# Transformer layer: windowed latent attention with sinks and ternary-weight feed-forward

A Trainium2 kernel in raw Bass, and a series of changes to it. Each change is traced through the code, then its result is given.

The kernel handles four batches in a software pipeline: `schedule` emits `body` for passes -2 and -1, a `Fori` over passes 0 and 1, and passes 2 and 3, where `rows`, `front` and `back` select the row statistics, the projections and scores, and the softmax, values and feed-forward stages. Pass -1, the first with `front`, also finishes preparing the weights, including the ternary feed-forward matrices. PE writes three two-bank PSUM tensors `ring` and the single banks `acc` and `aux`; ACT copies or exponentiates them into fp16 high halves, and DVE subtracts to get the low halves of the copies. Every engine has its own instruction stream, and only hand-written semaphores order them: a `stage` holds a count per pass, and `wait` turns pass and step into a threshold.

## The inputs

The reference program's inputs, by name, type and shape:

~~~text
L0_attn_x: float32 [4, 256, 256]
L0_attn_Wq: float32 [256, 256]
L0_attn_Wkv_down: float32 [64, 256]
L0_attn_Wk_up: float32 [256, 64]
L0_attn_Wv_up: float32 [256, 64]
L0_attn_Wo: float32 [256, 256]
L0_ffn_w_fc: float32 [1024, 256]
L0_ffn_w_proj: float32 [256, 1024]
~~~

## The kernel

This version passes the check below. Parts that the changes do not touch are left out, as marked.

~~~python
import concourse.bass as bass
from concourse import mybir
from contextlib import ExitStack
B, T, C, L, H, F = 4, 256, 256, 64, 16, 1024
HD = C // H
P = 128
WINDOW, SINK = 64, 4
TT_ = T // P
CC = C // P
FC = F // P
G = 4
NT = H // G
BLK = 64
VW = HD + 1
QB = 128.0
LN_EPS, FFN_EPS = 1e-5, 1e-6
BIAS_ROWS = BLK + 2 * H + SINK
MASKED = -(2.0 ** 100)
NORM = 2.0 ** 8
KV_SCALE = 2.0 ** -6
LEAST = 2.0 ** -32
def layer_kernel(nc, x, wq, wkv, wku, wvu, wo, wfc, wproj, c_idf, c_idh, c_idb, c_mask0, c_mask1,
                 c_msink, c_bias, c_mov, c_rowlo, c_gmask, c_vsmask, c_vsones, out):
    fp32 = mybir.dt.float32
    bf16, fp16 = mybir.dt.bfloat16, mybir.dt.float16
    ALU = mybir.AluOpType
    ACT = mybir.ActivationFunctionType
    AX = mybir.AxisListType
    ctx = ExitStack()
    with ctx:
        def sb(name, shape, dt):
            return ctx.enter_context(nc.sbuf_tensor(name, shape, dt))
        def sem(name):
            return ctx.enter_context(nc.semaphore(name))
# ... lines 35 to 103 left out
        Q = sb("Q", [P, NT, T], fp16)
        KH = sb("KH", [P, NT, T], fp16)
        KL = sb("KL", [P, NT, T], fp16)
        BDH = sb("BDH", [P, NT, P], fp16)
        BDL = sb("BDL", [P, NT, P], fp16)
        VH = sb("VH", [P, 3, H, VW], fp16)
        VL = sb("VL", [P, 3, H, VW], fp16)
        vs32 = sb("vs32", [H * SINK, H, HD], fp32)
        VSH = sb("VSH", [H * SINK, H, VW], fp16)
        VSL = sb("VSL", [H * SINK, H, VW], fp16)
# ... lines 114 to 118 left out
        EH = sb("EH", [P, G, NT, T], fp16)
        EL = sb("EL", [P, G, NT, T], fp16)
        ES32 = sb("ES32", [H * SINK, T], fp32)
        ESH = sb("ESH", [H * SINK, T], fp16)
        ESL = sb("ESL", [H * SINK, T], fp16)
# ... lines 124 to 145 left out
        ring = [ctx.enter_context(nc.psum_tensor(f"ring{i}", [P, 2, 512], fp32)) for i in range(3)]
        aux = ctx.enter_context(nc.psum_tensor("aux", [P, 512], fp32))
        acc = ctx.enter_context(nc.psum_tensor("acc", [P, 512], fp32))
        ps_wq, ps_wku, ps_wvu = ring[0][:, 0, :], ring[0][0:L, 1, 0:C], ring[0][0:L, 1, C:2 * C]
        ps_wkv, ps_wo = ring[1][:, 0, 0:CC * L], ring[1][:, 1, :]
        def stage(name, per):
            return sem(name), per, 0
        primed = []
        def primed_stage(name, per):
            primed.append(sem(name))
            return primed[-1], per, 1
        ld_id = sem("ld_id"); ld_const = sem("ld_const"); ld_wf = sem("ld_wf"); ld_wp = sem("ld_wp")
        ld_w = [sem(f"ld_w{n}") for n in ("q", "kv", "ku", "vu", "o")]
        ld_x = stage("ld_x", 16); ld_res = stage("ld_res", 16); st_out = primed_stage("st_out", 16)
        memsets = sem("memsets")
        N_SET = 8
        N_CONST = 16 * 11
        passed = sem("passed")
        w_tr = sem("w_tr"); w_ev = sem("w_ev"); w_lo = sem("w_lo"); w_sq = sem("w_sq"); w_sqtot = sem("w_sqtot")
        bounds = sem("bounds"); roots = sem("roots"); scales = sem("scales"); undo = sem("undo")
        w_abs = sem("w_abs"); w_tot = sem("w_tot"); means = sem("means"); w_thr = sem("w_thr"); w_neg = sem("w_neg"); w_tern = sem("w_tern")
        dve_pro = sem("dve_pro"); pool_pro = sem("pool_pro")
        tr_x = stage("tr_x", 1); mm_lat = stage("mm_lat", 1); mm_q = stage("mm_q", 1)
        mm_k = stage("mm_k", 1); mm_v = stage("mm_v", 1)
        xh_ok = stage("xh_ok", 1); xl_ok = stage("xl_ok", 1); th_ok = stage("th_ok", 1); tl_ok = stage("tl_ok", 1)
        lath_ok = stage("lath_ok", 2); latl_ok = stage("latl_ok", 2); qh_ok = stage("qh_ok", 1); q_ok = stage("q_ok", 1)
        kh_ok = stage("kh_ok", 1); kl_ok = stage("kl_ok", 1); bd_ok = stage("bd_ok", 2)
        vh_ok = stage("vh_ok", 1); v_ok = stage("v_ok", 1); vs_ok = stage("vs_ok", 3)
        var1 = stage("var1", TT_); rstd1 = stage("rstd1", 1); xn_ok = stage("xn_ok", TT_)
        nmx_ok = stage("nmx_ok", 1); cx_ok = stage("cx_ok", TT_); gx_ok = stage("gx_ok", TT_); gxq_ok = stage("gxq_ok", 1); tx_ok = stage("tx_ok", TT_); a1_ok = stage("a1_ok", 1)
# ... lines 176 to 185 left out
        DF, DB = 7, 10
        dve_f = stage("dve_f", DF); dve_b = stage("dve_b", DB)
        def wait(eng, st, b, k=None):
            s, per, start = st
            v = b * per + (per if k is None else k) + start
            if not isinstance(v, int) or v > start:
                eng.wait_ge(s, v)
        def wait_before(eng, st, b):
            wait(eng, st, b, 0)
# ... lines 195 to 200 left out
        USES = (
# ... lines 202 to 209 left out
        NU = len(USES)
        assert NU % 3 == 0
        AT = {(n, i): u for u, (n, i, _) in enumerate(USES)}
# ... lines 213 to 238 left out
        def hidden_slot(i, front):
            return ring[AT[("t2T", i)] % 3] if front else ring[AT[("p2", 1 + i)] % 3]
        def ffn_bank(front):
            return acc if front else ring[AT[("p2", 3)] % 3][:, 0, :]
        def schedule(eng, body):
            body(-2, False, False, True)
            body(-1, False, True, True)
            with eng.Fori(0, B - 2) as b:
                body(b, True, True, True)
            body(B - 2, True, True, False)
            body(B - 1, True, False, False)
# ... lines 250 to 263 left out
            def body(b, back, front, rows):
                if back:
                    wait_before(sp, xa_ok, b)
                    sp.dma_start(xres[:], x_v[b]).then_inc(ld_res[0], 16)
                    wait(sp, o_ok, b)
                    sp.dma_start(out_v[b], ob[:]).then_inc(st_out[0], 16)
# ... lines 270 to 359 left out
        def _(act):
# ... lines 361 to 384 left out
            def body(b, back, front, rows):
                f = b + 1
                def exponentials(r):
                    gp, tp = divmod(r, 2)
                    at = (slice(None), slice(2 * gp, 2 * gp + 2), slice(2 * tp, 2 * tp + 2))
                    src = ring[AT[("p2", r)] % 3]
                    wait(act, s2, b, r + 1)
                    if r == 0:
                        wait_before(act, el_ok, b)
                    nc.scalar.activation(E32[:, r], src[:], ACT.Exp, scale=un[:, 0:1]).then_inc(ex[0], 1)
                    nc.scalar.activation(EH[at].rearrange("p g t q -> p g (t q)"), src[:], ACT.Exp, scale=un[:, 0:1]).then_inc(exh[0], 1)
                if back and rows:
                    wait(act, xn_ok, b + 1)
# ... lines 398 to 406 left out
                if front:
                    wait(act, tr_x, f)
                    src = ring[AT[("f_tr", 0)] % 3]
                    if back:
                        wait(act, mm_q, b)
                    nc.scalar.activation(xhT[:], src[:, 0, :].rearrange("p (c t) -> p c t", c=CC), ACT.Copy).then_inc(xh_ok[0], 1)
                    if back:
                        wait(act, fc, b)
                    nc.scalar.activation(thT[:], src[:, 1, :].rearrange("p (c t) -> p c t", c=CC), ACT.Copy).then_inc(th_ok[0], 1)
                    if not back:
                        up_weights()
                if back:
                    wait(act, s2s, b)
                    wait_before(act, pv, b)
                    for e in (ES32, ESH):
                        nc.scalar.activation(e[:], aux[0:H * SINK, 0:T], ACT.Exp, scale=un[0:H * SINK, 0:1]).then_inc(exs[0], 1)
                    for r in range(3):
                        exponentials(r)
                if front:
                    wait(act, mm_lat, f)
                    if back:
                        wait(act, mm_v, b)
                    nc.scalar.activation(latH[:], aux[0:L, 0:T], ACT.Copy).then_inc(lath_ok[0], 1)
                    nc.scalar.activation(latSH[:], aux[0:L, 0:SINK].unsqueeze(1).to_broadcast([L, H, SINK]),
                                         ACT.Copy).then_inc(lath_ok[0], 1)
                    if not back:
                        weights()
                if back:
                    exponentials(3)
                if front:
# ... lines 437 to 439 left out
                    nc.scalar.activation(qh[:], ring[AT[("f_q", 0)] % 3][:].rearrange("p a n -> p (a n)"), ACT.Copy).then_inc(qh_ok[0], 1)
                    wait(act, mm_k, f)
                    if back:
                        wait(act, s2s, b)
                    nc.scalar.activation(KH[:].rearrange("p t n -> p (t n)"), ring[AT[("f_k", 0)] % 3][:].rearrange("p a n -> p (a n)"),
                                         ACT.Copy, scale=KV_SCALE).then_inc(kh_ok[0], 1)
                def hidden_high(i):
                    wait(act, tr_h, b, i + 1)
                    if i == 0:
                        wait_before(act, pr, b)
                    nc.scalar.activation(t2h[:, i].rearrange("p k n -> p (k n)"), hidden_slot(i, front)[:].rearrange("p a n -> p (a n)"),
                                         ACT.Copy).then_inc(t2h_ok[0], 1)
                if back:
                    hidden_high(0)
# ... lines 454 to 470 left out
                def transposed_high():
                    wait(act, tr_y, b)
                    wait_before(act, mm_wo, b)
                    nc.scalar.activation(yhT[:], aux[:].rearrange("p (c t) -> p c t", c=CC), ACT.Copy).then_inc(yh_ok[0], 1)
                def ffn_scaled(i):
                    wait(act, pr, b, i + 1)
                    wait(act, a2_ok, b, i + 1)
                    if i == 0:
                        wait_before(act, xa_ok, b)
                    nc.scalar.activation(ffn[:, i, :], ffn_bank(front)[:, i * C:(i + 1) * C], ACT.Copy, scale=a2[:, i:i + 1]).then_inc(ffn_ok[0], 1)
                if back and front:
                    transposed_high()
                    wait(act, pr, b)
                    ffn_scaled(0)
                    ffn_scaled(1)
                elif back:
                    wait(act, pr, b)
                    ffn_scaled(0)
                    ffn_scaled(1)
# ... lines 490 to 495 left out
                        nc.scalar.activation(txs[:, i, :], cx[:, i, :], ACT.Copy, scale=gxq[:, i:i + 1]).then_inc(tx_ok[0], 1)
                if back and front:
                    wait(act, mm_wo, b)
                    wait_before(act, o_ok, b)
                    nc.scalar.activation(att[:], aux[:].rearrange("p (i c) -> p i c", i=TT_), ACT.Copy, scale=un[:, 1:2]).then_inc(att_ok[0], 1)
            def weights():
                act.wait_ge(undo, 1)
                act.wait_ge(ld_wf, 16)
                for c in range(FC):
                    nc.scalar.activation(tern[:, 0, c * C:(c + 1) * C], wfc_r[:, c, :], ACT.Abs,
                                         accum_out=wsum[:, 0, c:c + 1]).then_inc(w_abs, 1)
            def weights_transposed():
                for c, src in enumerate((acc[:], aux[:])):
                    act.wait_ge(w_tr, 4 + c)
                    nc.scalar.activation(fcT[:, c, :], src.bitcast(fp16), ACT.Copy).then_inc(w_ev, 1)
                for j, src in enumerate((acc[:], aux[:])):
                    act.wait_ge(w_tr, 6 + j)
                    nc.scalar.activation(prT[:, 4 * j:4 * j + 4, :], src.bitcast(fp16).rearrange("p (k c) -> p k c", k=4),
                                         ACT.Copy).then_inc(w_ev, 1)
            schedule(act, body)
        @block.vector
        def _(dve):
            def flat(t):
                return t.rearrange("p a n -> p (a n)")
            pro = [0]
            def did_pro(ins):
                pro[0] += 1
                ins.then_inc(dve_pro, 1)
            def settle_pro():
                dve.wait_ge(dve_pro, pro[0])
            def squared_norms():
                dve.wait_ge(w_sqtot, 1)
                nc.vector.tensor_scalar(sq[:], acc[:, 0:10].rearrange("p (a c) -> p a c", a=5)[:, :, 0], LEAST, None, ALU.max).then_inc(bounds, 1)
            def scale_factors():
                dve.wait_ge(roots, 1)
                nc.vector.tensor_scalar(sc[:], rsq[:], NORM, None, ALU.mult).then_inc(scales, 1)
                did_pro(nc.vector.tensor_scalar(rr[:, 0:1], root[:, 0:1], root[:, 2:3], 1.0 / (NORM ** 2 * HD ** 0.5), ALU.mult, ALU.mult))
                did_pro(nc.vector.tensor_scalar(rr[:, 1:2], root[:, 4:5], root[:, 3:4], NORM ** -2, ALU.mult, ALU.mult))
                settle_pro()
                nc.vector.tensor_scalar(un[:], rr[:], root[:, 1:2], 1.0 / (NORM * KV_SCALE), ALU.mult, ALU.mult).then_inc(undo, 1)
            def weight_low_halves(up):
                def low(ev, k, lo, src, hi):
# ... lines 538 to 550 left out
            def weights():
                dve.wait_ge(w_tot, 1)
                did_pro(nc.vector.tensor_reduce(out=gam[:], in_=acc[:, 0:2 * FC].rearrange("p (a c) -> p a c", a=2), axis=AX.X, op=ALU.add))
                settle_pro()
                nc.vector.tensor_scalar(gam128[:], gam[:], 1.0 / (F * C * QB), None, ALU.mult).then_inc(means, 1)
                did_pro(nc.vector.tensor_scalar(thr[:], gam[:], 1.0 / (F * C), FFN_EPS, ALU.mult, ALU.add))
                settle_pro()
                nc.vector.tensor_scalar(nthr[:], thr[:], -0.5, None, ALU.mult).then_inc(w_thr, 1)
                nc.vector.tensor_scalar(thr[:], thr[:], 0.5, None, ALU.mult).then_inc(w_thr, 1)
            def weight_sums():
                dve.wait_ge(ld_wp, 16)
                nc.vector.tensor_reduce(out=wsum[:, 1, :], in_=flat(wpr_r).rearrange("p (a k) -> p a k", k=C), axis=AX.X, op=ALU.add,
                                        apply_absolute_value=True).then_inc(w_abs, 1)
            def ternary(n):
                w = flat((wfc_r, wpr_r)[n])
                if n == 0:
                    did_pro(nc.vector.tensor_scalar(neg_t[:, n], w, nthr[:, n:n + 1], None, ALU.is_lt))
                    settle_pro()
                    dve.wait_ge(w_thr, 2)
                else:
                    dve.wait_ge(w_neg, 1)
                nc.vector.scalar_tensor_tensor(out=tern[:, n], in0=w, scalar=thr[:, n:n + 1], in1=neg_t[:, n],
                                               op0=ALU.is_gt, op1=ALU.subtract).then_inc(w_tern, 1)
            def body(b, back, front, rows):
                f = b + 1
                steps = {"f": 0, "b": 0}
                def did(ins, w):
                    steps[w] += 1
                    ins.then_inc((dve_f if w == "f" else dve_b)[0], 1)
                def settle(w, how=wait):
                    how(dve, dve_f if w == "f" else dve_b, b + 2 if w == "f" else b, steps[w])
                def maxima(r):
                    wait(dve, s1, f, r + 1)
                    src = ring[AT[("f_p1", r)] % 3]
                    if r < 2:
                        nc.vector.tensor_reduce(out=mx[:, 0, 8 * r:8 * r + 8], in_=src[:].rearrange("p a (t k) -> p (a t) k", t=NT),
                                                axis=AX.X, op=ALU.max).then_inc(red1[0], 1)
                    else:
                        gp, tp = divmod(r - 2, 2)
                        o = mx[:, 1, :].rearrange("p (g t) -> p g t", g=G)[:, 2 * gp:2 * gp + 2, 2 * tp:2 * tp + 2]
                        nc.vector.tensor_reduce(out=o, in_=src[:, :, 0:2 * (T - BLK)].rearrange("p a (t k) -> p a t k", t=2),
                                                axis=AX.X, op=ALU.max).then_inc(red1[0], 1)
# ... lines 593 to 600 left out
                def row_norm():
                    wait(dve, rstd1, n)
                    wait(dve, var1, n)
                    if front:
                        wait(dve, tr_x, b + 1)
                    for i in range(TT_):
                        nc.vector.tensor_scalar(xn[:, i, :], xin[:, i, :], mv1[:, i, 0:1], rs1[:, i:i + 1],
                                                ALU.subtract, ALU.mult).then_inc(xn_ok[0], 1)
                    wait(dve, xn_ok, n)
                    for i in range(TT_):
                        did(nc.vector.bn_stats(st2[:, i, :], xn[:, i, :]), "f")
                    settle("f", wait_apart)
                    for i in range(TT_):
                        did(nc.vector.bn_aggr(mv2[:, i, :], st2[:, i, :]), "f")
                    settle("f")
                    nc.vector.tensor_scalar(nmx[:], mv2[:, :, 0], -1.0, None, ALU.mult).then_inc(nmx_ok[0], 1)
                def row_scale():
                    if back:
                        wait(dve, cx_ok, n)
                    else:
                        for i in range(TT_):
                            nc.vector.tensor_scalar(cx[:, i, :], xn[:, i, :], mv2[:, i, 0:1], None, ALU.subtract).then_inc(cx_ok[0], 1)
                        wait(dve, cx_ok, n)
                    if front:
                        wait(dve, pool_f, b + 1)
                    for i in range(TT_):
                        nc.vector.tensor_reduce(out=gx[:, i:i + 1], in_=cx[:, i, :], axis=AX.X, op=ALU.max,
                                                apply_absolute_value=True).then_inc(gx_ok[0], 1)
                    wait(dve, gx_ok, n)
                    did(nc.vector.reciprocal(gxr[:], gx[:]), "f")
                    settle("f")
                    nc.vector.tensor_scalar(gxq[:], gxr[:], QB, None, ALU.mult).then_inc(gxq_ok[0], 1)
                    if not back:
                        wait(dve, gxq_ok, n)
                        for i in range(TT_):
                            nc.vector.tensor_scalar(txs[:, i, :], cx[:, i, :], gxq[:, i:i + 1], None, ALU.mult).then_inc(tx_ok[0], 1)
                if back:
                    wait(dve, mT, b)
                    wait_before(dve, s2s, b)
                    nc.vector.tensor_copy(mov[BLK:BLK + 2 * H, :], aux[BLK:BLK + 2 * H, 0:T // 2].bitcast(bf16)).then_inc(mT_ok[0], 1)
                if not (back or front):
                    row_stats()
# ... lines 643 to 647 left out
                def hidden_centred(i):
                    wait(dve, gelu, b, i + 1)
                    for j in range(2):
                        did(nc.vector.bn_stats(sth[:, i, j, :], gl[:, i, 512 * j:512 * j + 512]), "b")
                    settle("b", wait_apart)
                    did(nc.vector.bn_aggr(mvh[:, i, :], flat(sth[:, i])), "b")
                    settle("b")
                    nc.vector.tensor_scalar(ch[:, i, :], gl[:, i, :], mvh[:, i, 0:1], None, ALU.subtract).then_inc(ch_ok[0], 1)
                def latents_low():
                    wait(dve, mm_lat, f)
                    wait(dve, lath_ok, f)
                    nc.vector.tensor_tensor(latL[:], aux[0:L, 0:T], latH[:], ALU.subtract).then_inc(latl_ok[0], 1)
                    nc.vector.tensor_tensor(latSL[:], aux[0:L, 0:SINK].unsqueeze(1).to_broadcast([L, H, SINK]), latSH[:], ALU.subtract).then_inc(latl_ok[0], 1)
                def hidden_scaled(i):
                    wait(dve, ch_ok, b, i + 1)
                    if i == 0:
                        wait_before(dve, a2_ok, b)
                    nc.vector.tensor_reduce(out=gh[:, i:i + 1], in_=ch[:, i, :], axis=AX.X, op=ALU.max,
                                            apply_absolute_value=True).then_inc(gh_ok[0], 1)
                    wait(dve, gh_ok, b, i + 1)
                    did(nc.vector.reciprocal(ghr[:, i:i + 1], gh[:, i:i + 1]), "b")
                    if i == 1 and front:
                        latents_low()
                    settle("b")
                    nc.vector.tensor_scalar(t2s[:, i, :], ch[:, i, :], ghr[:, i:i + 1], QB, ALU.mult, ALU.mult).then_inc(t2[0], 1)
                def hidden_low(i):
                    wait(dve, t2h_ok, b, i + 1)
                    nc.vector.tensor_tensor(t2l[:, i].rearrange("p k n -> p (k n)"), hidden_slot(i, front)[:].rearrange("p a n -> p (a n)"),
                                            t2h[:, i].rearrange("p k n -> p (k n)"), ALU.subtract).then_inc(t2l_ok[0], 1)
                if back:
                    hidden_centred(0)
                if front:
                    wait(dve, tr_x, f)
                    src = ring[AT[("f_tr", 0)] % 3]
                    wait(dve, xh_ok, f)
                    nc.vector.tensor_tensor(xlT[:], src[:, 0, :].rearrange("p (c t) -> p c t", c=CC), xhT[:], ALU.subtract).then_inc(xl_ok[0], 1)
                    wait(dve, th_ok, f)
                    nc.vector.tensor_tensor(tlT[:], src[:, 1, :].rearrange("p (c t) -> p c t", c=CC), thT[:], ALU.subtract).then_inc(tl_ok[0], 1)
                if front and not back:
                    weight_low_halves(up=True)
                if back:
                    hidden_scaled(0)
                if rows and (front or back):
                    row_stats()
                if front and not back:
                    weight_sums()
                if back:
                    hidden_centred(1)
                    hidden_scaled(1)
                if front and not back:
                    latents_low()
                if rows and (front or back):
                    row_norm()
                if front and not back:
                    weights()
                if front:
                    wait(dve, qh_ok, f)
                    if not back:
                        dve.wait_ge(ld_const, N_CONST)
                        dve.wait_ge(memsets, N_SET)
                    nc.vector.scalar_tensor_tensor(out=flat(Q), in0=qh[:], scalar=rowlo[:, 0:1],
# ... lines 709 to 711 left out
                    nc.vector.scalar_tensor_tensor(out=flat(KL), in0=ring[AT[("f_k", 0)] % 3][:].rearrange("p a n -> p (a n)"), scalar=KV_SCALE,
                                                   in1=flat(KH), op0=ALU.mult, op1=ALU.subtract).then_inc(kl_ok[0], 1)
                    wait(dve, kl_ok, f)
                    for d, s in ((BDH, KH), (BDL, KL)):
                        o = flat(d).rearrange("p (t n) -> p t n", t=NT)
                        o = bass.AP(o.tensor, o.offset, [o.ap[0], [P + SINK, NT], [NT * SINK, G], [1, SINK]])
                        nc.vector.tensor_tensor(o, s[:, :, 0:SINK].unsqueeze(2).to_broadcast([P, NT, G, SINK]),
                                                gmask[:].unsqueeze(1).unsqueeze(3).to_broadcast([P, NT, G, SINK]), ALU.mult).then_inc(bd_ok[0], 1)
                    if not back:
                        ternary(0)
# ... lines 722 to 725 left out
                if back:
                    for i in range(TT_):
# ... lines 728 to 733 left out
                        nc.vector.tensor_tensor(y[:, i, :].rearrange("p (h d) -> p h d", h=H), o[:, :, 0:HD],
                                                rden[:, i, :].unsqueeze(2).to_broadcast([P, H, HD]), ALU.mult).then_inc(y_ok[0], 1)
                if back and front:
                    hidden_low(1)
                if front:
                    wait(dve, vh_ok, f)
                    nc.vector.scalar_tensor_tensor(out=VL[:, :, :, 0:HD], in0=ring[AT[("f_v", 0)] % 3][:].rearrange("p a n -> p (a n)")[:, 0:3 * C]
                                                   .rearrange("p (j h d) -> p j h d", j=3, h=H), scalar=KV_SCALE, in1=VH[:, :, :, 0:HD],
                                                   op0=ALU.mult, op1=ALU.subtract).then_inc(v_ok[0], 1)
                    wait(dve, mm_v, f)
                    nc.vector.scalar_tensor_tensor(out=vs32[:], in0=ring[AT[("f_v", 0)] % 3][0:H * SINK, 1, C:2 * C].rearrange("p (h d) -> p h d", h=H), scalar=KV_SCALE,
                                                   in1=vsmask[:].unsqueeze(2).to_broadcast([H * SINK, H, HD]), op0=ALU.mult, op1=ALU.mult).then_inc(vs_ok[0], 1)
                if back:
                    wait(dve, yh_ok, b)
                    wait_before(dve, mm_wo, b)
                    nc.vector.tensor_tensor(ylT[:], aux[:].rearrange("p (c t) -> p c t", c=CC), yhT[:], ALU.subtract).then_inc(yl_ok[0], 1)
                if rows and back:
                    row_scale()
                if front:
                    for r in range(6):
                        if not back and r == 3:
                            ternary(1)
                        if not back and r == 5:
                            row_scale()
                        maxima(r)
                    nc.vector.tensor_reduce(out=flat(smx), in_=ring[AT[("f_p1", 5)] % 3][:, 0, 512 - TT_ * H * SINK:512].rearrange("p (h s) -> p h s", s=SINK),
                                            axis=AX.X, op=ALU.max).then_inc(red1s[0], 1)
                    wait(dve, red1, f)
                    wait(dve, red1s, f)
                    nc.vector.tensor_tensor(flat(mm), flat(mx), flat(smx), ALU.max).then_inc(mm_ok[0], 1)
# ... lines 764 to 768 left out
                    nc.vector.scalar_tensor_tensor(out=mhl[:, :, 1, :], in0=mm[:], scalar=-1.0, in1=mhl[:, :, 0, :],
                                                   op0=ALU.mult, op1=ALU.subtract).then_inc(m_ok[0], 1)
                if back and not front:
                    wait(dve, mm_wo, b)
                    wait(dve, xa_ok, b)
                    wait_before(dve, st_out, b)
                    nc.vector.scalar_tensor_tensor(out=ob[:], in0=aux[:].rearrange("p (i c) -> p i c", i=TT_), scalar=un[:, 1:2],
                                                   in1=xff[:], op0=ALU.mult, op1=ALU.add).then_inc(o_ok[0], 1)
                assert not rows or steps["f"] == DF, steps
                assert not back or steps["b"] == DB, steps
            schedule(dve, body)
        @block.tensor
        def _(pe):
            def flat(t):
                return t.rearrange("p a n -> p (a n)")
            pe.wait_ge(ld_id, 16)
            pe.wait_ge(ld_w[0], 16)
            for c in range(CC):
                for r in range(CC):
                    last = nc.tensor.transpose(ps_wq[:, c * C + r * P:c * C + (r + 1) * P], wq_r[:, r, c * P:(c + 1) * P], idf[:])
            last.then_inc(w_tr, 1)
            pe.wait_ge(ld_w[1], 16)
            for c in range(CC):
                nc.tensor.transpose(ps_wkv[:, c * L:(c + 1) * L], wkv_r[:, c * P:(c + 1) * P], idf[0:L, 0:L])
            for n, (w, dst) in enumerate(((wku_r, ps_wku), (wvu_r, ps_wvu))):
                pe.wait_ge(ld_w[2 + n], 16)
                for r in range(CC):
                    last = nc.tensor.transpose(dst[:, r * P:(r + 1) * P], w[:, r, :], idf[:])
            last.then_inc(w_tr, 1)
            pe.wait_ge(ld_w[4], 16)
            for c in range(CC):
                for r in range(CC):
                    last = nc.tensor.transpose(ps_wo[:, c * C + r * P:c * C + (r + 1) * P], wo_r[:, r, c * P:(c + 1) * P], idf[:])
            last.then_inc(w_tr, 1)
            pe.wait_ge(w_sq, 5)
            nc.tensor.matmul(acc[:, 0:10], ones[:], flat(wsq), start=True, stop=True).then_inc(w_sqtot, 1)
            N_EV, N_LO = 6, 9
            HALVES = ((0, 0), (0, 1), (1, 0))
            def weight_totals():
                pe.wait_ge(w_abs, FC + 1)
                pe.wait_ge(bounds, 1)
                nc.tensor.matmul(acc[:, 0:2 * FC], ones[:], flat(wsum), start=True, stop=True).then_inc(w_tot, 1)
            def first_ternary():
                pe.wait_ge(w_tern, 1)
                pe.wait_ge(means, 1)
                wait(pe, latl_ok, 0)
                for c, dst in enumerate((acc[:], aux[:])):
                    for k in range(FC):
                        last = nc.tensor.transpose(dst.bitcast(fp16)[:, k * P:(k + 1) * P],
                                                   tern[:, 0, k * C + c * P:k * C + (c + 1) * P], idh[:])
                    last.then_inc(w_tr, 1)
            def second_ternary():
                pe.wait_ge(w_tern, 2)
                for j, dst in enumerate((acc[:], aux[:])):
                    pe.wait_ge(w_ev, N_EV + 1 + j)
                    for k in range(4):
                        for c in range(CC):
                            last = nc.tensor.transpose(dst.bitcast(fp16)[:, k * C + c * P:k * C + (c + 1) * P],
                                                       tern[:, 1, c * F + (4 * j + k) * P:c * F + (4 * j + k + 1) * P], idh[:])
                    last.then_inc(w_tr, 1)
            def body(b, back, front, rows):
                f = b + 1
                def slot(name, i=0):
                    return take(pe, name, i, b, back, front)
                def fc_tile(i):
                    if i == 0:
                        wait(pe, th_ok, b); wait(pe, tl_ok, b)
# ... lines 836 to 849 left out
                def window_scores(r):
                    if r == 0:
                        if not back:
                            pe.wait_ge(ld_const, N_CONST)
                        wait(pe, q_ok, f)
                        wait(pe, kh_ok, f)
                    s = slot("f_p1", r)
                    q0, k0, heads, mask = (0, 0, range(NT), mask0) if r < 2 else (P, BLK, range(2 * (r % 2), 2 * (r % 2) + 2), mask1)
                    n, gp = mask.shape[1], (r if r < 2 else (r - 2) // 2)
                    for a in range(2):
                        nc.tensor.matmul(s[:, a, 0:n * len(heads)].rearrange("p (t k) -> p t k", t=len(heads)), idb[:],
                                         mask[:].unsqueeze(1).to_broadcast([P, len(heads), n]), start=True, stop=False, skip_group_check=True)
                    for j, t in enumerate(heads):
                        for a in range(2):
                            g = 32 * (2 * gp + a)
                            last = nc.tensor.matmul(s[:, a, n * j:n * j + n], Q[g:g + 32, t, q0:q0 + P], KH[g:g + 32, t, k0:k0 + n],
                                                    start=False, stop=True, skip_group_check=True)
                    if r == 5:
                        last = sink_scores(s[:, 0, 512 - TT_ * H * SINK:512])
                    last.then_inc(s1[0], 1)
# ... lines 870 to 946 left out
                def k_products():
                    wait(pe, lath_ok, f)
                    wait(pe, latl_ok, f)
                    if not back:
                        pe.wait_ge(w_lo, N_LO)
                    s = slot("f_k")
                    for t in range(NT):
                        for n, (l_half, w_half) in enumerate(HALVES):
                            last = nc.tensor.matmul(s[:, t // 2, (t % 2) * T:(t % 2 + 1) * T],
                                                    wkT[:, w_half, G * t:G * t + G].rearrange("p h d e -> p (h d e)"), (latH, latL)[l_half][:],
                                                    start=(n == 0), stop=(n == 2), skip_group_check=True)
                    last.then_inc(mm_k[0], 1)
                def hidden_transposed(i):
                    wait(pe, t2, b, i + 1)
                    if front:
                        slot("t2T", i)
                    else:
                        wait(pe, exh, b, 2 + i)
                    s = hidden_slot(i, front)
                    for k in range(FC):
                        last = nc.tensor.transpose(s[:, k // 4, (k % 4) * P:(k % 4 + 1) * P], t2s[:, i, k * P:(k + 1) * P], idf[:])
                    last.then_inc(tr_h[0], 1)
                def second_product(i):
                    wait(pe, t2h_ok, b, i + 1)
                    wait(pe, t2l_ok, b, i + 1)
                    o = ffn_bank(front)
                    if not front:
                        wait(pe, exh, b)
                    for k in range(FC):
                        for src in (t2h, t2l):
                            last = nc.tensor.matmul(o[:, i * C:(i + 1) * C], src[:, i, k, :], prT[:, k, :],
                                                    start=(k == 0 and src is t2h), stop=(k == FC - 1 and src is t2l), skip_group_check=True)
                    last.then_inc(pr[0], 1)
                def values(probs, probs_sink, parts_v, first, rounds=range(4)):
                    for i, o in ((0, acc), (1, aux)):
                        for n, (_, vsink) in enumerate(parts_v if 0 in rounds else ()):
                            nc.tensor.matmul(o[:, 0:H * VW], probs_sink[:, i * P:(i + 1) * P], vsink[:].rearrange("p h d -> p (h d)"),
                                             start=(first and n == 0), stop=False, skip_group_check=True)
                        for h in range(H):
                            t, g = divmod(h, G)
                            if 2 * (g // 2) + t // 2 not in rounds:
                                continue
                            parts = ((0, P, 0, 0),) if i == 0 else ((0, BLK, P, 1), (BLK, BLK, P + BLK, 2))
                            for p0, m, q0, v in parts:
                                for w, _ in parts_v:
                                    last = nc.tensor.matmul(o[p0:p0 + m, h * VW:(h + 1) * VW], probs[:, g, t, q0:q0 + m], w[:, v, h, :],
                                                            start=False, stop=not first, skip_group_check=True)
                        if not first:
                            last.then_inc(pv[0], 1)
                if front:
                    q_products()
                    k_products()
                    if not back:
                        weight_totals()
                if back:
                    if front:
                        hidden_transposed(0)
                    wait(pe, vs_ok, b)
                    wait(pe, exs, b)
                    wait_before(pe, ffn_ok, b)
                    if front:
                        wait(pe, exh, b)
                        wait(pe, latl_ok, f)
                        values(EH, ESH, ((VH, VSH), (VL, VSL)), True)
                        hidden_transposed(1)
                    else:
                        for r in range(4):
                            wait(pe, exh, b, r + 1)
                            values(EH, ESH, ((VH, VSH), (VL, VSL)), True, (r,))
                            if r in (1, 2):
                                hidden_transposed(r - 1)
                        second_product(0)
                        second_product(1)
                    wait(pe, els, b)
                    wait(pe, el_ok, b)
                    values(EL, ESL, ((VH, VSH),), False)
                if front:
                    s = slot("f_v")
                    for j in range(3):
                        for n, (l_half, w_half) in enumerate(HALVES):
                            last = nc.tensor.matmul(s[:, j // 2, (j % 2) * C:(j % 2 + 1) * C], (latH, latL)[l_half][:, BLK * j:BLK * j + P],
                                                    wvT[:, w_half], start=(n == 0), stop=(n == 2), skip_group_check=True)
                    for n, (l_half, w_half) in enumerate(HALVES):
                        last = nc.tensor.matmul(s[0:H * SINK, 1, C:2 * C], (latSH, latSL)[l_half][:].rearrange("p h s -> p (h s)"), wvT[:, w_half],
                                                start=(n == 0), stop=(n == 2), skip_group_check=True)
                    last.then_inc(mm_v[0], 1)
                if back:
                    wait(pe, y_ok, b)
                    for c in range(CC):
                        for i in range(TT_):
                            last = nc.tensor.transpose(aux[:, c * T + i * P:c * T + (i + 1) * P], y[:, i, c * P:(c + 1) * P], idf[:])
                    last.then_inc(tr_y[0], 1)
                for i in range(TT_):
                    if back and front:
                        second_product(i)
                    if i == 1 and back:
                        wait(pe, yh_ok, b)
                        wait(pe, yl_ok, b)
                        for j in range(TT_):
                            for n, (y_half, w_half) in enumerate(HALVES):
                                for c in range(CC):
                                    last = nc.tensor.matmul(aux[:, j * C:(j + 1) * C], (yhT, ylT)[y_half][:, c, j * P:(j + 1) * P], woT[:, w_half, c, :],
                                                            start=(n == 0 and c == 0), stop=(n == 2 and c == CC - 1), skip_group_check=True)
                        last.then_inc(mm_wo[0], 1)
                    if front:
                        for r in range(3 * i, 3 * i + 3):
                            window_scores(r)
                            if not back and r == 2:
                                first_ternary()
                            if not back and r == 4:
                                second_ternary()
                if front and not back:
                    pe.wait_ge(w_ev, N_EV + 4)
            schedule(pe, body)
def shape_constants():
    import numpy as np
    def bf16_bits(a):
        return (np.ascontiguousarray(a, np.float32).view(np.uint32) >> 16).astype(np.uint16)
    k = {}
    k["c_idf"] = np.eye(P, dtype=np.float32)
    k["c_idh"] = np.eye(P, dtype=np.float16)
    k["c_idb"] = bf16_bits(np.eye(P))
    q, j = np.arange(T)[:, None], np.arange(T)[None, :]
    band = (j <= q) & (j >= q - (WINDOW - 1))
    mask = np.where(band, 0.0, MASKED)
    k["c_mask0"] = bf16_bits(mask[0:P, 0:P])
    k["c_mask1"] = bf16_bits(mask[P:T, BLK:T])
    sink = np.where(np.arange(SINK)[None, :] <= q - WINDOW, 0.0, MASKED)
    k["c_msink"] = bf16_bits(np.tile(sink[0:P], (1, H)))
    bias = np.zeros((BIAS_ROWS, 2 * H + 1, P), np.float32)
    for hm in range(H):
        bias[0:BLK, hm] = mask[0:BLK, 0:P]
        bias[0:BLK, H + hm] = mask[BLK:P, 0:P]
        for n in (hm, H + hm):
            bias[BLK + hm, n] = bias[BLK + H + hm, n] = 1.0
        bias[BLK + hm, 2 * H, hm * SINK:(hm + 1) * SINK] = 1.0
        bias[BLK + H + hm, 2 * H, hm * SINK:(hm + 1) * SINK] = 1.0
        for s in range(SINK):
            bias[BLK + 2 * H + s, 2 * H, hm * SINK + s] = MASKED
    k["c_bias"] = bf16_bits(bias)
    mov = np.zeros((BIAS_ROWS, T), np.float32)
    mov[0:BLK] = np.tile(np.eye(BLK), (1, T // BLK))
    mov[BLK + 2 * H:] = (sink != 0).T
    k["c_mov"] = bf16_bits(mov)
    p = np.arange(P)
    k["c_rowlo"] = -((p % 32) >= HD).astype(np.float32)[:, None]
    k["c_gmask"] = (p[:, None] // 32 == np.arange(G)[None, :]).astype(np.float32)
    hm = np.arange(H * SINK) // SINK
    own = ((hm % NT) * G + hm // NT)[:, None] == np.arange(H)[None, :]
    k["c_vsmask"] = own.astype(np.float32)
    k["c_vsones"] = np.zeros((H * SINK, H, VW), np.float16)
    k["c_vsones"][:, :, HD] = own
    return k
_INS = ["L0_attn_x", "L0_attn_Wq", "L0_attn_Wkv_down", "L0_attn_Wk_up", "L0_attn_Wv_up", "L0_attn_Wo",
        "L0_ffn_w_fc", "L0_ffn_w_proj"]
def kernel(**inputs):
# ... lines 1103 to 1108 left out
    for name, a in {**given, **shape_constants()}.items():
        arrays[f"in_{name}"] = a
        args.append(nc.dram_tensor(f"in_{name}", a.shape, mybir.dt.from_np(a.dtype), kind="ExternalInput").ap())
    args.append(nc.dram_tensor("out_0", (B, T, C), mybir.dt.float32, kind="ExternalOutput").ap())
# ... lines 1113 to 1116 left out
~~~

## The check

Each version is built for the chip and then run in the instruction-level simulator with its race detector on. The run must end, and the outputs must be finite and agree with the reference within bounds. A version can fail by a data race (a PSUM bank conflict among them), a semaphore race, a deadlock, NaN or inf, wrong values, a read of memory that it has not written, or a refusal by the build. The simulator fills memory that was never written with NaN and refuses most reads of bytes that still belong to an earlier tile.

## Change 1, to the kernel above

~~~diff
--- before.py
+++ after.py
@@ -21,7 +21,7 @@
 LEAST = 2.0 ** -32
 def layer_kernel(nc, x, wq, wkv, wku, wvu, wo, wfc, wproj, c_idf, c_idh, c_idb, c_mask0, c_mask1,
                  c_msink, c_bias, c_mov, c_rowlo, c_gmask, c_vsmask, c_vsones, out):
-    fp32 = mybir.dt.float32
+    fp32, fp32r = mybir.dt.float32, mybir.dt.float32r
     bf16, fp16 = mybir.dt.bfloat16, mybir.dt.float16
     ALU = mybir.AluOpType
     ACT = mybir.ActivationFunctionType
@@ -499,7 +499,6 @@
                     wait_before(act, o_ok, b)
                     nc.scalar.activation(att[:], aux[:].rearrange("p (i c) -> p i c", i=TT_), ACT.Copy, scale=un[:, 1:2]).then_inc(att_ok[0], 1)
             def weights():
-                act.wait_ge(undo, 1)
                 act.wait_ge(ld_wf, 16)
                 for c in range(FC):
                     nc.scalar.activation(tern[:, 0, c * C:(c + 1) * C], wfc_r[:, c, :], ACT.Abs,
@@ -977,15 +976,13 @@
                             last = nc.tensor.matmul(o[:, i * C:(i + 1) * C], src[:, i, k, :], prT[:, k, :],
                                                     start=(k == 0 and src is t2h), stop=(k == FC - 1 and src is t2l), skip_group_check=True)
                     last.then_inc(pr[0], 1)
-                def values(probs, probs_sink, parts_v, first, rounds=range(4)):
+                def values(probs, probs_sink, parts_v, first):
                     for i, o in ((0, acc), (1, aux)):
-                        for n, (_, vsink) in enumerate(parts_v if 0 in rounds else ()):
+                        for n, (_, vsink) in enumerate(parts_v):
                             nc.tensor.matmul(o[:, 0:H * VW], probs_sink[:, i * P:(i + 1) * P], vsink[:].rearrange("p h d -> p (h d)"),
                                              start=(first and n == 0), stop=False, skip_group_check=True)
                         for h in range(H):
                             t, g = divmod(h, G)
-                            if 2 * (g // 2) + t // 2 not in rounds:
-                                continue
                             parts = ((0, P, 0, 0),) if i == 0 else ((0, BLK, P, 1), (BLK, BLK, P + BLK, 2))
                             for p0, m, q0, v in parts:
                                 for w, _ in parts_v:
@@ -999,22 +996,19 @@
                     if not back:
                         weight_totals()
                 if back:
-                    if front:
-                        hidden_transposed(0)
+                    hidden_transposed(0)
+                    if not front:
+                        hidden_transposed(1)
                     wait(pe, vs_ok, b)
                     wait(pe, exs, b)
+                    wait(pe, exh, b)
                     wait_before(pe, ffn_ok, b)
                     if front:
-                        wait(pe, exh, b)
                         wait(pe, latl_ok, f)
-                        values(EH, ESH, ((VH, VSH), (VL, VSL)), True)
+                    values(EH, ESH, ((VH, VSH), (VL, VSL)), True)
+                    if front:
                         hidden_transposed(1)
                     else:
-                        for r in range(4):
-                            wait(pe, exh, b, r + 1)
-                            values(EH, ESH, ((VH, VSH), (VL, VSL)), True, (r,))
-                            if r in (1, 2):
-                                hidden_transposed(r - 1)
                         second_product(0)
                         second_product(1)
                     wait(pe, els, b)
~~~

The change drops ACT's wait on `undo` in `weights`, removes the per-round split of `values`, and in the last pass issues both `hidden_transposed` calls before `values`. Two things are to be checked: whether every ACT read of `un` is ordered after the DVE write that increments `undo`, and whether `hidden_transposed(1)` ahead of `values` has its `t2` and `exh` waits met by work not queued behind it.

In the lines printed, ACT reads `un` only under `if back`, first in pass 0 after `wait(act, s2s, b)`. In the kernel above ACT's eight `w_abs` increments came after `undo`; `pe.wait_ge(w_abs, FC + 1)` needs all eight, and DVE's `weights` opens with `dve.wait_ge(w_tot, 1)`. So the write of `un` must stand ahead of `weights` on DVE, whose queue the Trainium skill's PSUM page calls strict FIFO. `ternary(0)` follows and feeds `first_ternary` through `w_tern`, and ACT waits at `act.wait_ge(w_tr, 4 + c)`. PE ends pass -1 on `pe.wait_ge(w_ev, N_EV + 4)`, which counts ACT's copies behind that wait. The write is ordered before PE's back passes, and so before the scores that `s2s` counts.

In the last pass `hidden_transposed(1)` waits for two `t2` increments, from `hidden_scaled`, and three `exh` increments, from `exponentials(0)` to `exponentials(2)`. The first `values` call has `first` true, and `last.then_inc(pv[0], 1)` stands under `if not first`. It signals no engine, so neither source can await it. The third `exh` also ends ACT's reads of the slot being overwritten.

Verdict: it passes the check.

Result: the version passed the check.

## Change 2, on top of change 1

This one passes the check and is taken as given; later changes start from it.

~~~diff
--- before.py
+++ after.py
@@ -161,12 +161,11 @@
         N_SET = 8
         N_CONST = 16 * 11
         passed = sem("passed")
-        w_tr = sem("w_tr"); w_ev = sem("w_ev"); w_lo = sem("w_lo"); w_sq = sem("w_sq"); w_sqtot = sem("w_sqtot")
-        bounds = sem("bounds"); roots = sem("roots"); scales = sem("scales"); undo = sem("undo")
-        w_abs = sem("w_abs"); w_tot = sem("w_tot"); means = sem("means"); w_thr = sem("w_thr"); w_neg = sem("w_neg"); w_tern = sem("w_tern")
-        dve_pro = sem("dve_pro"); pool_pro = sem("pool_pro")
+        w_tr = sem("w_tr"); w_ev = sem("w_ev"); w_sq = sem("w_sq"); w_lo = sem("w_lo"); w_thr = sem("w_thr"); w_neg = sem("w_neg"); w_sqtot = sem("w_sqtot"); bounds = sem("bounds"); roots = sem("roots"); scales = sem("scales"); undo = sem("undo"); w_abs = sem("w_abs"); w_tot = sem("w_tot"); w_tern = sem("w_tern")
+        dve_pro = sem("dve_pro"); means = sem("means")
+        pool_pro = sem("pool_pro")
         tr_x = stage("tr_x", 1); mm_lat = stage("mm_lat", 1); mm_q = stage("mm_q", 1)
-        mm_k = stage("mm_k", 1); mm_v = stage("mm_v", 1)
+        mm_k = stage("mm_k", 1); mm_v = stage("mm_v", 1);
         xh_ok = stage("xh_ok", 1); xl_ok = stage("xl_ok", 1); th_ok = stage("th_ok", 1); tl_ok = stage("tl_ok", 1)
         lath_ok = stage("lath_ok", 2); latl_ok = stage("latl_ok", 2); qh_ok = stage("qh_ok", 1); q_ok = stage("q_ok", 1)
         kh_ok = stage("kh_ok", 1); kl_ok = stage("kl_ok", 1); bd_ok = stage("bd_ok", 2)
~~~

## Change 3, on top of change 2

~~~diff
--- before.py
+++ after.py
@@ -154,8 +154,7 @@
         def primed_stage(name, per):
             primed.append(sem(name))
             return primed[-1], per, 1
-        ld_id = sem("ld_id"); ld_const = sem("ld_const"); ld_wf = sem("ld_wf"); ld_wp = sem("ld_wp")
-        ld_w = [sem(f"ld_w{n}") for n in ("q", "kv", "ku", "vu", "o")]
+        ld_id = sem("ld_id"); ld_const = sem("ld_const"); ld_w = [sem(f"ld_w{n}") for n in ("q", "kv", "ku", "vu", "o")]; ld_wf = sem("ld_wf"); ld_wp = sem("ld_wp")
         ld_x = stage("ld_x", 16); ld_res = stage("ld_res", 16); st_out = primed_stage("st_out", 16)
         memsets = sem("memsets")
         N_SET = 8
@@ -419,8 +418,10 @@
                     wait_before(act, pv, b)
                     for e in (ES32, ESH):
                         nc.scalar.activation(e[:], aux[0:H * SINK, 0:T], ACT.Exp, scale=un[0:H * SINK, 0:1]).then_inc(exs[0], 1)
-                    for r in range(3):
-                        exponentials(r)
+                    exponentials(0)
+                    exponentials(1)
+                if back:
+                    exponentials(2)
                 if front:
                     wait(act, mm_lat, f)
                     if back:
@@ -651,11 +652,6 @@
                     did(nc.vector.bn_aggr(mvh[:, i, :], flat(sth[:, i])), "b")
                     settle("b")
                     nc.vector.tensor_scalar(ch[:, i, :], gl[:, i, :], mvh[:, i, 0:1], None, ALU.subtract).then_inc(ch_ok[0], 1)
-                def latents_low():
-                    wait(dve, mm_lat, f)
-                    wait(dve, lath_ok, f)
-                    nc.vector.tensor_tensor(latL[:], aux[0:L, 0:T], latH[:], ALU.subtract).then_inc(latl_ok[0], 1)
-                    nc.vector.tensor_tensor(latSL[:], aux[0:L, 0:SINK].unsqueeze(1).to_broadcast([L, H, SINK]), latSH[:], ALU.subtract).then_inc(latl_ok[0], 1)
                 def hidden_scaled(i):
                     wait(dve, ch_ok, b, i + 1)
                     if i == 0:
@@ -664,8 +660,6 @@
                                             apply_absolute_value=True).then_inc(gh_ok[0], 1)
                     wait(dve, gh_ok, b, i + 1)
                     did(nc.vector.reciprocal(ghr[:, i:i + 1], gh[:, i:i + 1]), "b")
-                    if i == 1 and front:
-                        latents_low()
                     settle("b")
                     nc.vector.tensor_scalar(t2s[:, i, :], ch[:, i, :], ghr[:, i:i + 1], QB, ALU.mult, ALU.mult).then_inc(t2[0], 1)
                 def hidden_low(i):
@@ -691,9 +685,13 @@
                     weight_sums()
                 if back:
                     hidden_centred(1)
+                if back:
                     hidden_scaled(1)
-                if front and not back:
-                    latents_low()
+                if front:
+                    wait(dve, mm_lat, f)
+                    wait(dve, lath_ok, f)
+                    nc.vector.tensor_tensor(latL[:], aux[0:L, 0:T], latH[:], ALU.subtract).then_inc(latl_ok[0], 1)
+                    nc.vector.tensor_tensor(latSL[:], aux[0:L, 0:SINK].unsqueeze(1).to_broadcast([L, H, SINK]), latSH[:], ALU.subtract).then_inc(latl_ok[0], 1)
                 if rows and (front or back):
                     row_norm()
                 if front and not back:
@@ -748,11 +746,12 @@
                 if rows and back:
                     row_scale()
                 if front:
-                    for r in range(6):
-                        if not back and r == 3:
-                            ternary(1)
-                        if not back and r == 5:
-                            row_scale()
+                    for r in range(3):
+                        maxima(r)
+                    if not back:
+                        ternary(1)
+                if front:
+                    for r in range(3, 6):
                         maxima(r)
                     nc.vector.tensor_reduce(out=flat(smx), in_=ring[AT[("f_p1", 5)] % 3][:, 0, 512 - TT_ * H * SINK:512].rearrange("p (h s) -> p h s", s=SINK),
                                             axis=AX.X, op=ALU.max).then_inc(red1s[0], 1)
@@ -772,6 +771,8 @@
                     wait_before(dve, st_out, b)
                     nc.vector.scalar_tensor_tensor(out=ob[:], in0=aux[:].rearrange("p (i c) -> p i c", i=TT_), scalar=un[:, 1:2],
                                                    in1=xff[:], op0=ALU.mult, op1=ALU.add).then_inc(o_ok[0], 1)
+                if rows and front and not back:
+                    row_scale()
                 assert not rows or steps["f"] == DF, steps
                 assert not back or steps["b"] == DB, steps
             schedule(dve, body)
@@ -824,6 +825,7 @@
                             last = nc.tensor.transpose(dst.bitcast(fp16)[:, k * C + c * P:k * C + (c + 1) * P],
                                                        tern[:, 1, c * F + (4 * j + k) * P:c * F + (4 * j + k + 1) * P], idh[:])
                     last.then_inc(w_tr, 1)
+                pe.wait_ge(w_ev, N_EV + 4)
             def body(b, back, front, rows):
                 f = b + 1
                 def slot(name, i=0):
@@ -1044,12 +1046,10 @@
                     if front:
                         for r in range(3 * i, 3 * i + 3):
                             window_scores(r)
-                            if not back and r == 2:
-                                first_ternary()
-                            if not back and r == 4:
-                                second_ternary()
+                    if front and not back and i == 0:
+                        first_ternary()
                 if front and not back:
-                    pe.wait_ge(w_ev, N_EV + 4)
+                    second_ternary()
             schedule(pe, body)
 def shape_constants():
     import numpy as np
~~~

The change inlines `latents_low` after `hidden_scaled(1)`, moves the first pass's `row_scale` to the end of the DVE body and `second_ternary` after the last `window_scores`, and regroups other statements. Two things are to be checked: whether the first-pass waits on `w_tern`, `w_tr` and `w_ev` form no cycle, and whether nothing in the first pass needs `tx_ok` or `dve_f` increments before the moved `row_scale`.

PE keeps `first_ternary` behind `window_scores(2)` and issues `second_ternary` behind `window_scores(5)`. DVE runs the inlined `latL` and `latSL` subtractions, then `weights`, `ternary(0)`, `maxima(0)` to `maxima(2)` and `ternary(1)`, so of the score rounds both `w_tern` increments need only 0 to 2. In passes 0 to 2 the subtractions move behind only `settle("b")` and the `t2s` write of `hidden_scaled(1)`, which wait on DVE's own reciprocal. Three groups of weight transposes bring `w_tr` to 3 and `first_ternary` makes 4 and 5. ACT's two copies raise `w_ev` to 7 and 8, the values of `N_EV + 1 + j`; `w_tr` 6 and 7 then give 9 and 10, which is `N_EV + 4`. Every wait looks back to an earlier link, and `maxima`, which read the score rounds, wait on `s1` alone, so no circle forms.

The moved `row_scale` writes `txs` for the next batch. `row_norm`, ahead of it in either order, waits `wait(dve, tr_x, b + 1)` at batch 0, so the first pass's transposes are already finished. Its reciprocal is the last of the `DF` = 7 steps; `maxima(5)` and the `smx` reduction, which it passes, count on `red1` and `red1s`. `settle("f")` thus asks for the same count, and the assertion still follows. No printed wait in this pass asks for batch 1's `tx_ok` or for that last `dve_f` step ahead of it.

Verdict: it passes the check.

Result: the version passed the check.

## Change 4, on top of change 2

~~~diff
--- before.py
+++ after.py
@@ -154,8 +154,7 @@
         def primed_stage(name, per):
             primed.append(sem(name))
             return primed[-1], per, 1
-        ld_id = sem("ld_id"); ld_const = sem("ld_const"); ld_wf = sem("ld_wf"); ld_wp = sem("ld_wp")
-        ld_w = [sem(f"ld_w{n}") for n in ("q", "kv", "ku", "vu", "o")]
+        ld_id = sem("ld_id"); ld_const = sem("ld_const"); ld_w = [sem(f"ld_w{n}") for n in ("q", "kv", "ku", "vu", "o")]; ld_wf = sem("ld_wf"); ld_wp = sem("ld_wp")
         ld_x = stage("ld_x", 16); ld_res = stage("ld_res", 16); st_out = primed_stage("st_out", 16)
         memsets = sem("memsets")
         N_SET = 8
@@ -419,8 +418,10 @@
                     wait_before(act, pv, b)
                     for e in (ES32, ESH):
                         nc.scalar.activation(e[:], aux[0:H * SINK, 0:T], ACT.Exp, scale=un[0:H * SINK, 0:1]).then_inc(exs[0], 1)
-                    for r in range(3):
-                        exponentials(r)
+                    exponentials(0)
+                    exponentials(1)
+                if back:
+                    exponentials(2)
                 if front:
                     wait(act, mm_lat, f)
                     if back:
@@ -651,11 +652,6 @@
                     did(nc.vector.bn_aggr(mvh[:, i, :], flat(sth[:, i])), "b")
                     settle("b")
                     nc.vector.tensor_scalar(ch[:, i, :], gl[:, i, :], mvh[:, i, 0:1], None, ALU.subtract).then_inc(ch_ok[0], 1)
-                def latents_low():
-                    wait(dve, mm_lat, f)
-                    wait(dve, lath_ok, f)
-                    nc.vector.tensor_tensor(latL[:], aux[0:L, 0:T], latH[:], ALU.subtract).then_inc(latl_ok[0], 1)
-                    nc.vector.tensor_tensor(latSL[:], aux[0:L, 0:SINK].unsqueeze(1).to_broadcast([L, H, SINK]), latSH[:], ALU.subtract).then_inc(latl_ok[0], 1)
                 def hidden_scaled(i):
                     wait(dve, ch_ok, b, i + 1)
                     if i == 0:
@@ -664,8 +660,6 @@
                                             apply_absolute_value=True).then_inc(gh_ok[0], 1)
                     wait(dve, gh_ok, b, i + 1)
                     did(nc.vector.reciprocal(ghr[:, i:i + 1], gh[:, i:i + 1]), "b")
-                    if i == 1 and front:
-                        latents_low()
                     settle("b")
                     nc.vector.tensor_scalar(t2s[:, i, :], ch[:, i, :], ghr[:, i:i + 1], QB, ALU.mult, ALU.mult).then_inc(t2[0], 1)
                 def hidden_low(i):
@@ -691,9 +685,13 @@
                     weight_sums()
                 if back:
                     hidden_centred(1)
+                if back:
                     hidden_scaled(1)
-                if front and not back:
-                    latents_low()
+                if front:
+                    wait(dve, mm_lat, f)
+                    wait(dve, lath_ok, f)
+                    nc.vector.tensor_tensor(latL[:], aux[0:L, 0:T], latH[:], ALU.subtract).then_inc(latl_ok[0], 1)
+                    nc.vector.tensor_tensor(latSL[:], aux[0:L, 0:SINK].unsqueeze(1).to_broadcast([L, H, SINK]), latSH[:], ALU.subtract).then_inc(latl_ok[0], 1)
                 if rows and (front or back):
                     row_norm()
                 if front and not back:
@@ -748,11 +746,12 @@
                 if rows and back:
                     row_scale()
                 if front:
-                    for r in range(6):
-                        if not back and r == 3:
-                            ternary(1)
-                        if not back and r == 5:
-                            row_scale()
+                    for r in range(3):
+                        maxima(r)
+                    if not back:
+                        ternary(1)
+                if front:
+                    for r in range(3, 6):
                         maxima(r)
                     nc.vector.tensor_reduce(out=flat(smx), in_=ring[AT[("f_p1", 5)] % 3][:, 0, 512 - TT_ * H * SINK:512].rearrange("p (h s) -> p h s", s=SINK),
                                             axis=AX.X, op=ALU.max).then_inc(red1s[0], 1)
@@ -772,6 +771,8 @@
                     wait_before(dve, st_out, b)
                     nc.vector.scalar_tensor_tensor(out=ob[:], in0=aux[:].rearrange("p (i c) -> p i c", i=TT_), scalar=un[:, 1:2],
                                                    in1=xff[:], op0=ALU.mult, op1=ALU.add).then_inc(o_ok[0], 1)
+                if rows and front and not back:
+                    row_scale()
                 assert not rows or steps["f"] == DF, steps
                 assert not back or steps["b"] == DB, steps
             schedule(dve, body)
@@ -824,6 +825,7 @@
                             last = nc.tensor.transpose(dst.bitcast(fp16)[:, k * C + c * P:k * C + (c + 1) * P],
                                                        tern[:, 1, c * F + (4 * j + k) * P:c * F + (4 * j + k + 1) * P], idh[:])
                     last.then_inc(w_tr, 1)
+                pe.wait_ge(w_ev, N_EV + 4)
             def body(b, back, front, rows):
                 f = b + 1
                 def slot(name, i=0):
@@ -996,8 +998,6 @@
                         weight_totals()
                 if back:
                     hidden_transposed(0)
-                    if not front:
-                        hidden_transposed(1)
                     wait(pe, vs_ok, b)
                     wait(pe, exs, b)
                     wait(pe, exh, b)
@@ -1005,11 +1005,7 @@
                     if front:
                         wait(pe, latl_ok, f)
                     values(EH, ESH, ((VH, VSH), (VL, VSL)), True)
-                    if front:
-                        hidden_transposed(1)
-                    else:
-                        second_product(0)
-                        second_product(1)
+                    hidden_transposed(1)
                     wait(pe, els, b)
                     wait(pe, el_ok, b)
                     values(EL, ESL, ((VH, VSH),), False)
@@ -1044,12 +1040,10 @@
                     if front:
                         for r in range(3 * i, 3 * i + 3):
                             window_scores(r)
-                            if not back and r == 2:
-                                first_ternary()
-                            if not back and r == 4:
-                                second_ternary()
+                    if front and not back and i == 0:
+                        first_ternary()
                 if front and not back:
-                    pe.wait_ge(w_ev, N_EV + 4)
+                    second_ternary()
             schedule(pe, body)
 def shape_constants():
     import numpy as np
~~~

The change moves `latents_low`, the first pass's `row_scale` and `second_ternary` later, and gives the back half of PE's body one sequence for all passes, with `hidden_transposed(1)` after the first `values`. Two things are to be checked: whether `pr` receives in the last pass every increment that `ffn_scaled` awaits, and whether the first-pass waits on `w_tern`, `w_tr` and `w_ev` can all be met.

`second_product` ends in `last.then_inc(pr[0], 1)`. The loop over `TT_` calls it under `if back and front`, and the diff deletes the two calls of the `else` branch. Passes 0, 1 and 2 add two each; `body(B - 1, True, False, False)` adds none. There ACT takes `elif back:` and stops at `wait(act, pr, b)`, which asks for the pass's own two increments. `transposed_high` is defined just above that branch, so its call for this pass lies behind the wait, and `yh_ok` is not raised. PE stops at `wait(pe, yh_ok, b)`, DVE at `wait(dve, yh_ok, b)`. DVE's write of `ob` is behind that, so SP waits on `o_ok` for good.

In the first pass `ternary(0)` precedes all `maxima` and `ternary(1)` follows `maxima(2)`. `w_tr` goes 3, then 4 and 5 from `first_ternary`; two copies bring `w_ev` to 7 and 8 for `second_ternary`, and `w_tr` 6 and 7 bring it to 10. Those waits are met, so the pipeline reaches the last pass and parks there.

Verdict: it deadlocks.

Result: the version deadlocked.

~~~text
DeadlockException: Deadlock detected!
simulate(): machine quiescent with 5 timeline(s) still parked — deadlock:
  The program has branches, so an instruction said to be still to come may never run.
  Core 0: ACT is stuck at I-634 (EventSemaphore, just before kernel.py:480): pr (Sem188) is 7 and must be >= 9. Everything found on this core that adds to it has run; PE I-2417 (Matmult, kernel.py:977) is the last in program order.
  Core 0: DVE is stuck at I-1121 (EventSemaphore, just before kernel.py:745): yh_ok (Sem177) is 3 and must be >= 4. ACT I-642 (Activation, kernel.py:474) would add 1, but comes 6 instructions after I-634, where ACT is stuck.
[cut]
~~~
